# A change to a kernel

A Trainium2 kernel in raw Bass. Each change is traced through the code before it is run; then its result is given, and at the end why.

## The inputs

From the reference program:

~~~python
kernel_name = 'mk_xattn_ffn_d1_seqx_r4_41db5a'
~~~

The reference program's inputs, by name, type and shape:

~~~text
x: float32 [8, 256, 256]
ctx_1024: float32 [8, 120, 256]
mask_SxS2_bk1: bool [256, 120]
mask_BxS2_bf0: bool [8, 120]
L0_xattn_Wq: float32 [256, 256]
L0_xattn_bq: float32 [256]
L0_xattn_Wk: float32 [256, 256]
L0_xattn_bk: float32 [256]
L0_xattn_Wv: float32 [256, 256]
L0_xattn_bv: float32 [256]
L0_xattn_Wo: float32 [256, 256]
L0_xattn_bo: float32 [256]
L0_ffn_router_w: float32 [256, 8]
L0_ffn_router_b: float32 [8]
L0_ffn_expert_w: float32 [8, 256, 256]
L0_ffn_expert_b: float32 [8, 256]
~~~

## The kernel

This version passes the check below. Parts that the changes do not touch are left out, as marked.

~~~python
from contextlib import ExitStack
import concourse.bass as bass
from concourse import mybir
F32 = mybir.dt.float32
F32R = mybir.dt.float32r
BF16 = mybir.dt.bfloat16
U8 = mybir.dt.uint8
U32 = mybir.dt.uint32
ALU = mybir.AluOpType
ACT = mybir.ActivationFunctionType
AX_X = mybir.AxisListType.X
P = 128
BIG = float(2 ** 100)
EPS = 1e-5
def xattn_moe_kernel(nc, x, ctx_in, attn_mask, key_mask, Wq, bq, Wk, bk, Wv, bv, Wo, bo,
                     router_w, router_b, expert_w, expert_b, out):
    B, T, D = x.shape
    S = ctx_in.shape[1]
    E = router_w.shape[1]
    H = 16
    DK = D // H
    SCALE = 1.0 / float(DK) ** 0.5
    KC = D // P
    TH = T // P
    HC = H // KC
    G = 4
    NF = H // 2
    NM = TH * H // G
    NT = B * TH
    SB = B - 2
    NS = SB * TH
    NB = NS + E - 1
    EP = E // 2
    NU = TH * EP
    HR = 8
    es = ExitStack()
    scr_h = nc.dram_tensor("sorted_h", [NB * P, D], F32).ap()
    scr_y = nc.dram_tensor("sorted_y", [NB * P, D], F32).ap()
    with es:
        def sb(name, shape, dt=F32):
            return es.enter_context(nc.sbuf_tensor(name, shape, dt))
        def sem(name):
            return es.enter_context(nc.semaphore(name))
# ... lines 44 to 66 left out
        XR = B
# ... lines 68 to 91 left out
        PR = 4
# ... lines 93 to 146 left out
        ps = [es.enter_context(nc.psum_tensor(f"ps{i}", [P, 512], F32)) for i in range(8)]
        TR, PJ, OV = ps[0], ps[1], ps[7]
        MX = [ps[2], ps[3]]
        ST = [ps[4], ps[5]]
        RT = ps[6]
# ... lines 152 to 155 left out
        WB = [MX[0], MX[1], ST[0], ST[1]]
        S_ = {}
        def s(name):
            if name not in S_:
                S_[name] = sem(name)
            return S_[name]
# ... lines 162 to 170 left out
        ITER = range(-2, B + 2)
        MAXIMA = [[0, 1], [2], [3], [4], [5], [6], [7], []]
        def hidden_buf(b):
            return (xH, xL) if b == B - 1 else (hH, hL)
        UB = [OV, ST[0], ST[1]] + [OV] * (NU - 3) + [(OV, PJ, TR)[n % 3] for n in range(NU)]
        def unit(u):
            b, n = SB + u // NU, u % NU
            return b, n // TH, n % TH, UB[u]
        TURN = [MX[0][:, 0:D], MX[1][:, 0:D]]
        PROD = [ST[0][:, 0:D], ST[1][:, 0:D]]
        @block.sync
        def _(sp):
            def load(b):
                sp.dma_start(xr[:, b, :, :], x[b].rearrange("(h p) d -> p h d", p=P)).then_inc(s(f"d_x{b}"), 16)
                if b >= 2:
                    sp.wait_ge(s("p_cT"), b - 1)
                sp.dma_start(ctxs[:, b % 2, :], ctx_in[b]).then_inc(s(f"d_c{b % 2}"), 16)
                if b >= 2:
                    sp.wait_ge(s("v_tb"), b - 1)
                sp.dma_start(kp8[:, b % 2, :], key_mask[b].partition_broadcast(P)).then_inc(s(f"d_k{b % 2}"), 16)
# ... lines 191 to 208 left out
            sp.wait_ge(s("g_e"), EP)
            sp.dma_start(e_nat[:, :, :], expert_w.rearrange("e (k p) d -> k p e d", p=P)[1]).then_inc(s("d_e"), 16)
            for b in range(4, B):
                load(b)
            def load_block(j):
                if j >= HR:
                    sp.wait_ge(s("p_bT"), j - HR + 1)
                sp.dma_start(hb[:, j % HR, :], scr_h[j * P:(j + 1) * P, :]).then_inc(s(f"d_hb{j % HR}"), 16)
            def store_block(j):
                sp.wait_ge(s("a_y"), j + 1)
                sp.dma_start(scr_y[j * P:(j + 1) * P, :], yb[:, j % HR, :]).then_inc(s(f"d_ys{j % HR}"), 16)
            sp.wait_ge(s("g_e"), KC * EP)
            sp.wait_ge(s("d_sc"), 16 * NS)
            for j in range(HR):
                load_block(j)
            for j in range(NB):
                if j + HR < NB:
                    load_block(j + HR)
                store_block(j)
            for t in list(range(NS, NT)) + list(range(NS)):
                if t < NS:
                    sp.wait_ge(s("v_fin"), t + 1)
                else:
                    sp.wait_ge(s("v_dn"), (t // TH - SB) * NU + (EP - 1) * TH + t % TH + 1)
                sp.dma_start(out[t // TH, (t % TH) * P:(t % TH + 1) * P, :], xr[:, t // TH, t % TH, :]).then_inc(s("d_out"), 16)
            sp.wait_ge(s("d_out"), 16 * NT)
        @block.gpsimd
        def _(pool):
            c = s("c_pool")
            pool.memset(identf[:, :], 0.0).then_inc(c, 1)
            pool.memset(identb[:, :], 0.0).then_inc(c, 1)
            pool.memset(sel[:, :, :], 0.0).then_inc(c, 1)
            pool.memset(ind[:, :], 1.0).then_inc(c, 1)
            pool.memset(mhalf[:, :], -0.5).then_inc(c, 1)
            pool.iota(iota8[:, :], pattern=[[1, E]], base=0, channel_multiplier=0,
                      allow_small_or_imprecise_dtypes=True).then_inc(c, 1)
            pool.memset(utri[:, :], 1.0).then_inc(c, 1)
            pool.memset(tri8[:, :, :], 1.0).then_inc(c, 1)
            pool.memset(onesb[:, :], 1.0).then_inc(c, 1)
            pool.iota(j128[:, :], pattern=[[P, NS]], base=0, channel_multiplier=0,
                      allow_small_or_imprecise_dtypes=True).then_inc(c, 1)
            pool.iota(jblk[:, :], pattern=[[1, NB]], base=0, channel_multiplier=0,
                      allow_small_or_imprecise_dtypes=True).then_inc(c, 1)
            pool.wait_ge(c, 11)
            for m in (identf, identb):
                pool.affine_select(out=m[:, :], in_=m[:, :], compare_op=ALU.not_equal, fill=1.0,
                                   base=0, pattern=[[-1, P]], channel_multiplier=1).then_inc(c, 1)
            pool.affine_select(out=sel[:, :, :], in_=sel[:, :, :], compare_op=ALU.not_equal, fill=1.0,
                               base=0, pattern=[[0, HC], [-1, S]], channel_multiplier=1).then_inc(c, 1)
            pool.affine_select(out=ind[:, :], in_=ind[:, :], compare_op=ALU.is_ge, fill=0.0,
                               base=0, pattern=[[-DK, HC]], channel_multiplier=1).then_inc(c, 1)
            pool.wait_ge(c, 15)
            pool.affine_select(out=sel[:, :, :], in_=sel[:, :, :], compare_op=ALU.not_equal, fill=1.0,
                               base=-S, pattern=[[-1, HC], [0, S]], channel_multiplier=1).then_inc(c, 1)
            pool.affine_select(out=ind[:, :], in_=ind[:, :], compare_op=ALU.is_ge, fill=0.0,
                               base=DK - 1, pattern=[[DK, HC]], channel_multiplier=-1).then_inc(c, 1)
            pool.affine_select(out=utri[:, :], in_=utri[:, :], compare_op=ALU.is_gt, fill=0.0,
                               base=0, pattern=[[1, P]], channel_multiplier=-1).then_inc(c, 1)
            pool.affine_select(out=tri8[:, :, :], in_=tri8[:, :, :], compare_op=ALU.is_gt, fill=0.0,
                               base=0, pattern=[[1, E], [-1, E]], channel_multiplier=0).then_inc(c, 1)
            def rsqrt1(b):
                pool.wait_ge(s("v_ve1"), b + 1)
                if b >= 1:
                    pool.wait_ge(s("v_xn"), b)
                pool.tensor_tensor(rs1[:, :], ve1[:, :], mhalf[:, :], ALU.pow).then_inc(s("g_r1"), 1)
            def add_bo(b):
                pool.wait_ge(s("v_xn"), b + 1)
                pool.tensor_tensor(xr[:, b, :, :], xr[:, b, :, :], bo_b[:, :].unsqueeze(1).to_broadcast([P, TH, D]),
                                   ALU.add).then_inc(s("g_xbo"), 1)
            def rsqrt2(b):
                pool.wait_ge(s("v_ve2"), b + 1)
                if b >= 1:
                    pool.wait_ge(s("v_hn"), b)
                pool.tensor_tensor(rs2[:, :], ve2[:, :], mhalf[:, :], ALU.pow).then_inc(s("g_r2"), 1)
            def scatter():
                pool.wait_ge(s("v_idx"), 1)
                pool.wait_ge(s("d_z"), 16)
                for t in range(NS):
                    pool.indirect_dma_start(scr_h, bass.IndirectOffsetOnAxis(ap=slot[:, t:t + 1], axis=0),
                                            hn[:, t, :], None).then_inc(s("d_sc"), 16)
            def gather():
                for i in range(HR):
                    pool.wait_ge(s(f"d_ys{i}"), 16 * len([j for j in range(NB) if j % HR == i]))
                for t in range(NS):
                    pool.indirect_dma_start(gy[:, t, :], None, scr_y,
                                            bass.IndirectOffsetOnAxis(ap=slot[:, t:t + 1], axis=0)).then_inc(s(f"d_gy{t}"), 16)
            def split_experts(n):
                k, e0 = n // EP, 2 * (n % EP)
                pool.wait_ge(s("d_e"), 16 * (k + 1))
                pool.tensor_copy(eH[:, k, e0:e0 + 2, :], e_nat[:, e0:e0 + 2, :]).then_inc(s("g_eH"), 1)
                pool.wait_ge(s("g_eH"), n + 1)
                pool.tensor_tensor(eL[:, k, e0:e0 + 2, :], e_nat[:, e0:e0 + 2, :],
                                   eH[:, k, e0:e0 + 2, :].bitcast(F32), ALU.subtract).then_inc(s("g_e"), 1)
            rsqrt1(0)
            pool.wait_ge(s("d_bias"), 16 * 8)
            add_bo(0)
            for i in ITER:
                if 0 < i + 2 < B:
                    rsqrt1(i + 2)
                    add_bo(i + 2)
                for n in {-2: [0, 1], -1: [2, 3], 1: [4], 2: [5], 3: [6], 4: [7]}.get(i, []):
                    split_experts(n)
                if 0 <= i - 1 < B:
                    rsqrt2(i - 1)
                if i - 2 == SB - 1:
                    scatter()
            gather()
        DENSE = {B: [[], [0], [1], [2], [], [3], [4], [5]],
                 B + 1: [[6], [7], [8], [9], [10], [11], [12], [13]]}
        SUMS = {B: [[], [], [], [], [], [0, 1, 2, 3], [4], [5]],
                B + 1: [[6], [7], [], [], [8, 9], [10, 11], [12], [13]]}
        STEPS = {B: [[], [], [], [], [], [0, 1, 2], [3, 4, 5], [6, 7, 8]],
                 B + 1: [[9, 10, 11], [12, 13, 14], [15, 16,17], [18, 19], [], [], [], []]}
        def at(table, i, f):
            return table[i][f] if i in table else []
        def left(table, n):
            return range(max(sum(table[B + 1], [])) + 1, n)
        RTb = RT[:, 0:KC * T // 2].bitcast(BF16).rearrange("p (c t) -> p c t", c=KC)
        @block.tensor
        def _(pe):
            pe.wait_ge(s("c_pool"), 19)
            for i in range(4):
                pe.wait_ge(s("d_w"), 64)
                for kin in range(KC):
                    for ko in range(KC):
                        t = pe.transpose(WB[i][:, kin * D + ko * P:kin * D + (ko + 1) * P],
                                         w_nat[:, i, ko, kin * P:(kin + 1) * P], identf[:, :])
                t.then_inc(s("p_w"), 1)
            def three(out_ap, l, r):
                n = 0
                for k in range(KC):
                    for a, c in ((l[0], r[0]), (l[0], r[1]), (l[1], r[0])):
                        n += 1
                        t = pe.matmul(out_ap, a(k), c(k), start=(n == 1), stop=(n == 3 * KC))
                return t
            def turn4(src):
                for k in range(KC):
                    for h in range(TH):
                        t = pe.transpose(TRk[:, k, h * P:(h + 1) * P], src(h, k), identf[:, :])
                return t
            def a_ctx_turn(b):
                pe.wait_ge(s(f"d_c{b % 2}"), 16 * (b // 2 + 1))
                for k in range(KC):
                    t = pe.transpose(TR[:, k * S:(k + 1) * S], ctxs[:, b % 2, k * P:(k + 1) * P], identf[0:S, 0:S])
                t.then_inc(s("p_cT"), 1)
            def a_keys(b):
                pe.wait_ge(s("v_cL"), b + 1)
                for m in range(KC):
                    t = three(PJ[:, m * S:(m + 1) * S],
                              (lambda k: wH[:, 1, k, m * P:(m + 1) * P], lambda k: wL[:, 1, k, m * P:(m + 1) * P]),
                              (lambda k: cH[:, k, :], lambda k: cL[:, k, :]))
                t.then_inc(s("p_k"), 1)
            def a_values(b):
                t = three(TR[0:S, 0:D], (lambda k: cH[:, k, :], lambda k: cL[:, k, :]),
                          (lambda k: wH[:, 2, k, :], lambda k: wL[:, 2, k, :]))
                t.then_inc(s("p_v"), 1)
            def a_x_turn(b):
                pe.wait_ge(s("v_xn"), b + 1)
                turn4(lambda h, k: xn[:, h, k * P:(k + 1) * P]).then_inc(s("p_xT"), 1)
            def a_queries(b):
                pe.wait_ge(s("v_xL"), b + 1)
                for m in range(KC):
                    t = three(PJk[:, m, :],
                              (lambda k: wH[:, 0, k, m * P:(m + 1) * P], lambda k: wL[:, 0, k, m * P:(m + 1) * P]),
                              (lambda k: xH[:, k, :], lambda k: xL[:, k, :]))
                t.then_inc(s("p_q"), 1)
            def mx(b, i):
                h, c, q = i // 4, (i // 2) % 2, i % 2
                if i == 0:
                    pe.wait_ge(s("a_kb"), b + 1)
                    pe.wait_ge(s("v_tb"), b + 1)
                    pe.wait_ge(s("a_qH"), KC * (b + 1))
                n = NM * b + i
                if n >= 2:
                    pe.wait_ge(s("v_mx"), n - 1)
                o = MX[i % 2][:, 0:G * S]
                hd = c * HC + q * G
                pe.matmul(o, qH[:, b % 3, c, h * P:(h + 1) * P], kbH[:, b % 3, hd:hd + G, :], start=True, stop=False)
                pe.matmul(o, identb[:, :], tb[:, b % 2, h, 0, 0:S].unsqueeze(1).to_broadcast([P, G, S]),
                          start=False, stop=True).then_inc(s("p_mx"), 1)
            def turn_bias(b):
                pe.wait_ge(s("v_mx"), NM * (b + 1))
                pe.wait_ge(s("a_tb"), b + 1)
                for c in range(KC):
                    for h in range(TH):
                        t = pe.transpose(RTb[:, c, h * P:(h + 1) * P], tb[:, b % 2, h, c, :], identb[:, :])
                t.then_inc(s("p_T"), 1)
            def st(b, f):
                n = NF * b + f
                if f == 0:
                    pe.wait_ge(s("a_T"), b + 1)
                    pe.wait_ge(s("v_kbL"), b + 1)
                    pe.wait_ge(s("v_qL"), b + 1)
                if n >= 2:
                    pe.wait_ge(s("a_exp"), n - 1)
                for j in range(2):
                    hd = 2 * f + j
                    c = hd // HC
                    o = ST[f % 2][0:S, j * T:(j + 1) * T]
                    pe.matmul(o, kbH[:, b % 3, hd, :], qH[:, b % 3, c, :], start=True, stop=False)
                    pe.matmul(o, kbL[:, b % 2, hd, :], qH[:, b % 3, c, :], start=False, stop=False)
                    pe.matmul(o, kbH[:, b % 3, hd, :], qL[:, b % 3, c, :], start=False, stop=False)
                    t = pe.matmul(o, sel[:, hd % HC, :], tT[:, b % 2, c, :], start=False, stop=True)
                t.then_inc(s("p_st"), 1)
            def pv(b, g):
                pe.wait_ge(s("a_exp"), NF * b + 2 * g + 2)
                pe.wait_ge(s("v_va"), b + 1)
                if g % 2 == 0 and (b or g):
                    pe.wait_ge(s("a_ov"), 2 * b + g // 2)
                for j in range(G):
                    hd = G * g + j
                    t = pe.matmul(OVg[32 * j:32 * j + 32, g % 2, :], va[:, b % 3, hd, :, :],
                                  pr[:, (hd // 2) % PR, hd % 2, :], start=True, stop=True)
                t.then_inc(s("p_pv"), 1)
            def c_out_turn(b):
                pe.wait_ge(s("a_ov"), 2 * b + 2)
                for h, bank in enumerate((TR, PJ)):
                    if h == 0:
                        read("v_va", b + 3)
                        read("v_hL", b - 1)
                    else:
                        read("v_kL", b + 3)
                    for g in range(H // G):
                        t = pe.transpose(bank[:, g * P:(g + 1) * P], ou[:, g, h * P:(h + 1) * P], identf[:, :])
                    t.then_inc(s("p_ot"), 1)
            def c_norm_turn(b):
                pe.wait_ge(s("v_on"), TH * (b + 1))
                turn4(lambda h, k: on[:, h, k * P:(k + 1) * P]).then_inc(s("p_on"), 1)
            def c_project(b):
                pe.wait_ge(s("v_onL"), b + 1)
                for h in range(TH):
                    t = three(PJk[:, h, :],
                              (lambda k: oH[:, k, h * P:(h + 1) * P], lambda k: oL[:, k, h * P:(h + 1) * P]),
                              (lambda k: wH[:, 3, k, :], lambda k: wL[:, 3, k, :]))
                t.then_inc(s("p_op"), 1)
            def c_hidden_turn(b):
                pe.wait_ge(s("v_hn"), b + 1)
                turn4(lambda h, k: hn[:, TH * b + h, k * P:(k + 1) * P]).then_inc(s("p_hT"), 1)
            def c_logits(b):
                pe.wait_ge(s("v_hL"), b + 1)
                hi, lo = hidden_buf(b)
                t = three(RT[0:E, 0:T], (lambda k: rH[:, k, :], lambda k: rL[:, k, :]),
                          (lambda k: hi[:, k, :], lambda k: lo[:, k, :]))
                t.then_inc(s("p_lg"), 1)
            def r_turn(b):
                pe.wait_ge(s("a_lg"), b + 1)
                for h in range(TH):
                    t = pe.transpose(RT[:, h * E:(h + 1) * E], lgT[:, h * P:(h + 1) * P], identf[0:E, 0:E])
                t.then_inc(s("p_lt"), 1)
            def r_gates_turn(b):
                pe.wait_ge(s("v_dsp"), b + 1)
                for h in range(TH):
                    t = pe.transpose(RT[0:E, h * P:(h + 1) * P], dsp[:, b % 2, h, :], identf[:, :])
                t.then_inc(s("p_dT"), 1)
            def r_bias(b):
                for h in range(TH):
                    t = pe.matmul(RTk[:, h, :], dT[:, h * P:(h + 1) * P], eb[:, :], start=True, stop=True)
                t.then_inc(s("p_bs"), 1)
            def r_ranks():
                n = NS * E
                pe.matmul(RT[:, 0:n], utri[:, :], oh[:, 0:NS, :], start=True, stop=False)
                pe.matmul(RT[:, 0:n], onesb[:, :], cum[:, 0:NS, :], start=False, stop=True)
                pe.matmul(RT[:, n:n + E], onesb[:, :], cum[:, NS, :], start=True, stop=True).then_inc(s("p_rk"), 1)
            experts = {}
            def load_experts(js):
                for j in js:
                    if j == 0:
                        pe.wait_ge(s("v_be"), 1)
                    if j < NB:
                        experts[j] = pe.value_load(be[0:1, j:j + 1], min_val=0, max_val=E - 1)
            def block_step(j):
                if j < NB:
                    pe.wait_ge(s(f"d_hb{j % HR}"), 16 * (j // HR + 1))
                    if j >= 2:
                        pe.wait_ge(s("v_bL"), j - 1)
                    for k in range(KC):
                        t = pe.transpose(TURN[j % 2][:, k * P:(k + 1) * P], hb[:, j % HR, k * P:(k + 1) * P], identf[:, :])
                    t.then_inc(s("p_bT"), 1)
                if j >= 1:
                    m = j - 1
                    e = experts.pop(m)
                    pe.wait_ge(s("v_bL"), m + 1)
                    if m == 0:
                        pe.wait_ge(s("v_dn"), 3)
                    if m >= 2:
                        pe.wait_ge(s("a_y"), m - 1)
                    three(PROD[m % 2].rearrange("p (o d) -> p o d", o=1),
                          (lambda k: bH[:, m % 2, k, :], lambda k: bL[:, m % 2, k, :]),
                          (lambda k: eH[:, k, bass.ds(e, 1), :], lambda k: eL[:, k, bass.ds(e, 1), :])).then_inc(s("p_by"), 1)
            def dense_unit(u):
                b, p, h, bank = unit(u)
                if u == 0:
                    pe.wait_ge(s("g_e"), KC * EP)
                if u % NU == 0:
                    pe.wait_ge(s("v_hL"), b + 1)
                if u == 0:
                    pe.wait_ge(s("a_exp"), NF * B)
                    pe.wait_ge(s("a_ov"), 2 * B)
                if bank is PJ:
                    pe.wait_ge(s("v_x1"), B)
                if bank is TR:
                    pe.wait_ge(s("v_hL"), B)
                before = [w for w in range(u) if UB[w] is bank]
                if before:
                    pe.wait_ge(s("v_dn"), before[-1] + 1)
                hi, lo = hidden_buf(b)
                three(bank[:, :].rearrange("p (e d) -> p e d", e=2),
                      (lambda k: hi[:, k, h * P:(h + 1) * P], lambda k: lo[:, k, h * P:(h + 1) * P]),
                      (lambda k: eH[:, k, 2 * p:2 * p + 2, :], lambda k: eL[:, k, 2 * p:2 * p + 2, :])).then_inc(s("p_dn"), 1)
            def read(name, b, per=1):
                if 0 <= b < B:
                    pe.wait_ge(s(name), per * (b + 1))
            a_ctx_turn(0)
            for i in ITER:
                A, M, C, R = i + 2, i + 1, i - 1, i - 2
                isA, isM, isS, isC, isR = (0 <= n < B for n in (A, M, i, C, R))
                for f in range(NF):
                    if isS and f:
                        st(i, f)
                    if f == 6 and i + 3 < B:
                        read("v_onL", C)
                        read("v_xL", A)
                        a_ctx_turn(i + 3)
                    if isM:
                        for n in MAXIMA[f]:
                            mx(M, n)
                    if f == 3 and isA:
                        read("v_va", A)
                        if isC:
                            pe.wait_ge(s("v_on"), TH * C + 1)
                        a_x_turn(A)
                    if f == 0:
                        if isC:
                            pv(C, 3)
                        if isA:
                            read("v_x1", R)
                            read("v_qL", M)
                            if i == -2:
                                pe.wait_ge(s("v_w"), 4)
                            a_keys(A)
                        if isS:
                            st(i, f)
                    if f == 1:
                        if isA:
                            read("v_hL", R)
                            a_values(A)
                        if isR:
                            read("a_T", i)
                            read("v_acc", R - 1)
                            if R == 0:
                                pe.wait_ge(s("v_r"), 1)
                            c_logits(R)
                    if f == 2:
                        if isC:
                            c_out_turn(C)
                        if isR:
                            r_turn(R)
                    if f == 3 and isS:
                        pv(i, 0)
                    if f == 4:
                        if isC:
                            read("v_xL", A)
                            c_norm_turn(C)
                        if isA:
                            read("v_kL", A)
                            a_queries(A)
                    if f == 5:
                        if isS:
                            pv(i, 1)
                        if isC:
                            read("v_qL", A)
                            c_project(C)
                        if R == SB - 1:
                            pe.wait_ge(s("v_dsp"), R + 1)
                            r_ranks()
                            pe.wait_ge(s("v_rk"), 1)
                        if isR:
                            r_gates_turn(R)
                    if f == 6:
                        if isR:
                            pe.wait_ge(s("a_dT"), R + 1)
                            r_bias(R)
                    if f == 7:
                        if isM:
                            read("v_acc", R)
                            turn_bias(M)
                        if isS:
                            pv(i, 2)
                        if isC:
                            read("v_cL", i + 3)
                            c_hidden_turn(C)
                    for u in at(DENSE, i, f):
                        dense_unit(u)
                    load_experts(at(STEPS, i, f))
                    for j in at(STEPS, i, f):
                        block_step(j)
            for j in left(STEPS, NB + 1):
                block_step(j)
            for u in left(DENSE, 2 * NU):
                dense_unit(u)
        @block.scalar
        def _(act):
            for i in range(4):
                act.wait_ge(s("p_w"), i + 1)
                act.activation(wH[:, i, :, :], WB[i][:, :], ACT.Copy).then_inc(s("a_w"), 1)
            def block_part(j):
                if j < NB:
                    act.wait_ge(s("p_bT"), j + 1)
                    if j >= 2:
                        act.wait_ge(s("p_by"), j - 1)
                    act.activation(bH[:, j % 2, :, :], TURN[j % 2], ACT.Copy).then_inc(s("a_bH"), 1)
                if j >= 1:
                    m = j - 1
                    act.wait_ge(s("p_by"), m + 1)
                    if m == 0:
                        act.wait_ge(s("p_pv"), 4 * B)
                    if m >= HR:
                        act.wait_ge(s(f"d_ys{m % HR}"), 16 * (m // HR))
                    act.activation(yb[:, m % HR, :], PROD[m % 2], ACT.Copy).then_inc(s("a_y"), 1)
            def exp(b, f):
                n = NF * b + f
                act.wait_ge(s("p_st"), n + 1)
                if n >= PR:
                    act.wait_ge(s("p_pv"), (n - PR) // 2 + 1)
                act.activation(pr[:, f % PR, :, :], ST[f % 2][0:S, :], ACT.Exp, scale=SCALE).then_inc(s("a_exp"), 1)
            def out_copy(b, half):
                act.wait_ge(s("p_pv"), 4 * b + 2 * half + 2)
                if b >= 1:
                    act.wait_ge(s("p_ot"), TH * b)
                act.activation(ou[:, 2 * half:2 * half + 2, :], OVg, ACT.Copy).then_inc(s("a_ov"), 1)
            def ctx_high(b):
                act.wait_ge(s("p_cT"), b + 1)
                if b >= 1:
                    act.wait_ge(s("p_v"), b)
                act.activation(cH[:, :, :], TR[:, 0:KC * S], ACT.Copy).then_inc(s("a_cH"), 1)
            def keys_high(b):
                act.wait_ge(s("p_k"), b + 1)
                if b >= 1:
                    act.wait_ge(s("v_kL"), b)
                    act.wait_ge(s("a_kb"), b)
                for m in range(KC):
                    act.activation(kH[:, m, :], PJ[:, m * S:(m + 1) * S], ACT.Identity,
                                   bias=bk_c[:, m:m + 1]).then_inc(s("a_kH"), 1)
            def keys_masked(b, n0, n1):
                if n0 == 0:
                    act.wait_ge(s("a_kH"), KC * (b + 1))
                    if b >= 3:
                        act.wait_ge(s("p_st"), NF * (b - 2))
                for h in range(n0, n1):
                    a = act.activation(kbH[:, b % 3, h, :], kH[:, h // HC, :].bitcast(F32), ACT.Copy,
                                       scale=ind[:, h % HC:h % HC + 1])
                if n1 == H:
                    a.then_inc(s("a_kb"), 1)
            def x_high(b):
                act.wait_ge(s("p_xT"), b + 1)
                if b >= 1:
                    act.wait_ge(s("p_q"), b)
                act.activation(xH[:, :, :], TR[:, :], ACT.Copy).then_inc(s("a_xH"), 1)
            def queries_high(b):
                act.wait_ge(s("p_q"), b + 1)
                for m in range(KC):
                    act.activation(qH[:, b % 3, m, :], PJk[:, m, :], ACT.Identity,
                                   bias=bq_c[:, m:m + 1]).then_inc(s("a_qH"), 1)
            def gate_exp(b):
                act.wait_ge(s("v_lc"), b + 1)
                act.activation(le[:, :, :], lc[:, :, :], ACT.Exp).then_inc(s("a_le"), 1)
            def norm_high(b):
                act.wait_ge(s("p_on"), b + 1)
                if b >= 1:
                    act.wait_ge(s("p_op"), b)
                act.activation(oH[:, :, :], TR[:, :], ACT.Copy).then_inc(s("a_onH"), 1)
            def hidden_high(b):
                act.wait_ge(s("p_hT"), b + 1)
                if b >= 1:
                    act.wait_ge(s("p_lg"), b)
                act.activation(hidden_buf(b)[0][:, :, :], TR[:, :], ACT.Copy).then_inc(s("a_hH"), 1)
            def bias_copy(b):
                act.wait_ge(s("p_T"), b + 1)
                if b >= 2:
                    act.wait_ge(s("p_st"), NF * (b - 1))
                act.activation(tT[:, b % 2, :, :], RTb, ACT.Copy).then_inc(s("a_T"), 1)
            def bias_double(b):
                act.wait_ge(s("v_tb"), b + 1)
                act.activation(tb[:, b % 2, :, 1, 0:S], tb[:, b % 2, :, 0, 0:S], ACT.Copy).then_inc(s("a_tb"), 1)
            def gates_copy(b):
                act.wait_ge(s("p_dT"), b + 1)
                act.activation(dT[:, :], RT[0:E, 0:T], ACT.Copy).then_inc(s("a_dT"), 1)
            def logits_copy(b):
                act.wait_ge(s("p_lg"), b + 1)
                act.activation(lgT[:, :], RT[0:E, 0:T], ACT.Copy).then_inc(s("a_lg"), 1)
            act.wait_ge(s("d_bias"), 16 * 8)
            act.wait_ge(s("c_pool"), 19)
            ctx_high(0)
            EARLY = [0, 0, 6, 10, 13, H, H, H, H]
            MASKED = [0, 0, 3, 6, 9, 12, 15, H, H]
            for i in ITER:
                A, M, C, R = i + 2, i + 1, i - 1, i - 2
                isA, isM, isS, isC, isR = (0 <= n < B for n in (A, M, i, C, R))
                for f in range(NF):
                    if f == 0:
                        if isC:
                            out_copy(C, 1)
                        if isA:
                            keys_high(A)
                    if isS:
                        exp(i, f)
                    if f == 1 and isR:
                        logits_copy(R)
                    if f == 2 and isM:
                        bias_double(M)
                    if f == 3 and isA:
                        x_high(A)
                    if f == 4:
                        if isR:
                            gate_exp(R)
                        if isC:
                            norm_high(C)
                        if isA:
                            queries_high(A)
                    if f == 5:
                        if isS:
                            out_copy(i, 0)
                        if isR:
                            gates_copy(R)
                    if f == 6 and i + 3 < B:
                        ctx_high(i + 3)
                    if f == 7:
# ... lines 736 to 739 left out
                    masked = EARLY if i < 0 else MASKED
                    if isA and masked[f + 1] > masked[f]:
                        keys_masked(A, masked[f], masked[f + 1])
                    for j in at(STEPS, i, f):
                        block_part(j)
                if i == -1:
                    act.activation(rH[:, :, :], r_nat[:, :, :], ACT.Copy).then_inc(s("a_r"), 1)
            for j in left(STEPS, NB + 1):
                block_part(j)
        @block.vector
        def _(v):
            cnt = [0]
            def link(ins):
                cnt[0] += 1
                ins.then_inc(s("dve"), 1)
                v.wait_ge(s("dve"), cnt[0])
# ... lines 756 to 759 left out
            def ln_stats(src, stt, mvt, vet, name):
                for h in range(TH):
                    i = v.bn_stats(stt[:, h, :], src(h))
                link(i)
                for h in range(TH):
                    i = v.bn_aggr(mvt[:, h, :], stt[:, h, :])
                link(i)
                v.tensor_scalar(vet[:, :], mvt[:, :, 1], EPS, None, ALU.add).then_inc(s(name), 1)
            def ln1_stats(b):
                v.wait_ge(s(f"d_x{b}"), 16)
                if b >= 1:
                    v.wait_ge(s("g_r1"), b)
                ln_stats(lambda h: xr[:, b, h, :], st1, mv1, ve1, "v_ve1")
            def ln1_apply(b):
                v.wait_ge(s("g_r1"), b + 1)
                if b >= 1:
                    v.wait_ge(s("p_xT"), b)
                for h in range(TH):
                    i = v.tensor_scalar(xn[:, h, :], xr[:, b, h, :], mv1[:, h, 0:1], rs1[:, h:h + 1],
                                        ALU.subtract, ALU.mult)
                i.then_inc(s("v_xn"), 1)
            def ctx_low(bn):
                v.wait_ge(s("a_cH"), bn + 1)
                v.tensor_tensor(cL[:, :, :], TR[:, 0:KC * S].rearrange("p (k s) -> p k s", k=KC),
                                cH[:, :, :].bitcast(F32), ALU.subtract).then_inc(s("v_cL"), 1)
# ... lines 785 to 797 left out
            def keys_low(bn):
                v.wait_ge(s("v_kL"), bn + 1)
                if bn >= 2:
                    v.wait_ge(s("p_st"), NF * (bn - 1))
                for m in range(KC):
                    i = v.tensor_tensor(kbL[:, bn % 2, m * HC:(m + 1) * HC, :],
                                        kL[:, bn % 2, m, :].unsqueeze(1).to_broadcast([P, HC, S]),
                                        ind[:, :].unsqueeze(2).to_broadcast([P, HC, S]), ALU.mult)
                i.then_inc(s("v_kbL"), 1)
            def mask_bias(bn):
                pn = bn % 2
                v.wait_ge(s(f"d_k{pn}"), 16 * (bn // 2 + 1))
                if bn >= 2:
                    v.wait_ge(s("p_T"), bn - 1)
                v.scalar_tensor_tensor(out=tb[:, pn, :, 0, 0:S],
                                       in0=kp8[:, pn, :].unsqueeze(1).to_broadcast([P, TH, S]),
                                       scalar=-BIG, in1=attnb[:, :, :], op0=ALU.mult, op1=ALU.add).then_inc(s("v_tb"), 1)
            def empty_rows(b):
                v.wait_ge(s("v_mx"), NM * (b + 1))
                link(v.tensor_scalar(mg[:, :], tb[:, b % 2, :, 0, S], BIG / 2, None, ALU.is_lt))
                link(v.reciprocal(mr[:, :], mg[:, :]))
                link(v.tensor_tensor(nanf[:, b % 2, :], mg[:, :], mr[:, :], ALU.mult))
            def x_low(bn):
                v.wait_ge(s("a_xH"), bn + 1)
                v.tensor_tensor(xL[:, :, :], TRk, xH[:, :, :].bitcast(F32), ALU.subtract).then_inc(s("v_xL"), 1)
            def queries_low(bn):
                pn = bn % 3
                v.wait_ge(s("a_qH"), KC * (bn + 1))
                if bn >= 3:
                    v.wait_ge(s("p_st"), NF * (bn - 2))
                for m in range(KC):
                    i = v.scalar_tensor_tensor(out=qL[:, pn, m, :], in0=PJk[:, m, :], scalar=bq_c[:, m:m + 1],
                                               in1=qH[:, pn, m, :].bitcast(F32), op0=ALU.add, op1=ALU.subtract)
                i.then_inc(s("v_qL"), 1)
            def route_logits(b):
                v.wait_ge(s("p_lt"), b + 1)
                link(v.tensor_tensor(lg[:, :, :], RT[:, 0:TH * E].rearrange("p (h e) -> p h e", h=TH),
                                     rb_b[:, :].unsqueeze(1).to_broadcast([P, TH, E]), ALU.add))
                for h in range(TH):
                    i = v.max(mx8[:, h, :], lg[:, h, :])
                link(i)
                v.tensor_tensor(lc[:, :, :], lg[:, :, :], mx8[:, :, 0:1].to_broadcast([P, TH, E]),
                                ALU.subtract).then_inc(s("v_lc"), 1)
                for h in range(TH):
                    i = v.max_index(ix8[:, h, :], mx8[:, h, :], lg[:, h, :])
                link(i)
                link(v.tensor_copy(ixf[:, :], ix8[:, :, 0]))
            def route_choice(b):
                for h in range(TH):
                    i = v.tensor_scalar(oh[:, TH * b + h, :], iota8[:, :], ixf[:, h:h + 1], None, ALU.is_equal)
                link(i)
                if b < SB:
                    for h in range(TH):
                        t = TH * b + h
                        link(v.tensor_tensor(cum[:, t + 1, :], cum[:, t, :], oh[:, t, :], ALU.add))
                v.wait_ge(s("a_le"), b + 1)
                link(v.tensor_reduce(sm[:, :], le[:, :, :], AX_X, ALU.add))
                link(v.reciprocal(gts[:, TH * b:TH * b + TH], sm[:, :]))
                for h in range(TH):
                    i = v.tensor_scalar(dsp[:, b % 2, h, :], oh[:, TH * b + h, :], gts[:, TH * b + h:TH * b + h + 1], None, ALU.mult)
                i.then_inc(s("v_dsp"), 1)
            def add_bias(b):
                v.wait_ge(s("p_bs"), b + 1)
                v.tensor_tensor(xr[:, b, :, :], xr[:, b, :, :], RTk, ALU.add).then_inc(s("v_acc"), 1)
            def ranks_copy():
                v.wait_ge(s("p_rk"), 1)
                v.tensor_copy(tot[:, :], RT[:, NS * E:NS * E + E])
                v.tensor_copy(rk[:, :, :], RT[:, 0:NS * E].rearrange("p (t e) -> p t e", t=NS)).then_inc(s("v_rk"), 1)
            def places():
                v.wait_ge(s("v_rk"), 1)
                link(v.tensor_tensor(cmpn[:, :, :], tot[:, :].unsqueeze(2).to_broadcast([P, E, NS]),
                                     j128[:, :].unsqueeze(1).to_broadcast([P, E, NS]), ALU.is_gt))
                link(v.tensor_reduce(nblk[:, :], cmpn[:, :, :], AX_X, ALU.add))
                link(v.tensor_tensor(trin[:, :, :], tri8[:, :, :], nblk[:, :].unsqueeze(1).to_broadcast([P, E, E]), ALU.mult))
                link(v.tensor_reduce(sbk[:, :], trin[:, :, :], AX_X, ALU.add))
                v.tensor_scalar(base[:, :], sbk[:, :], float(P), None, ALU.mult)
                link(v.tensor_tensor(endb[:, :], sbk[:, :], nblk[:, :], ALU.add))
                link(v.tensor_tensor(rk2[:, :, :], rk[:, :, :], base[:, :].unsqueeze(1).to_broadcast([P, NS, E]), ALU.add))
                link(v.tensor_tensor(rk[:, :, :], rk2[:, :, :], oh[:, 0:NS, :], ALU.mult))
                link(v.tensor_reduce(slotf[:, :], rk[:, :, :], AX_X, ALU.add))
                v.tensor_copy(slot[:, :], slotf[:, :]).then_inc(s("v_idx"), 1)
                link(v.tensor_tensor(cmpb[:, :, :], endb[:, :].unsqueeze(1).to_broadcast([P, NB, E]),
                                     jblk[:, :].unsqueeze(2).to_broadcast([P, NB, E]), ALU.is_le))
                link(v.tensor_reduce(bef[:, :], cmpb[:, :, :], AX_X, ALU.add))
                v.tensor_scalar(be[:, :], bef[:, :], float(E - 1), None, ALU.min).then_inc(s("v_be"), 1)
            def maxima(b, i):
                h, c, q = i // 4, (i // 2) % 2, i % 2
                v.wait_ge(s("p_mx"), NM * b + i + 1)
                v.tensor_reduce(tb[:, b % 2, h, c, S + q * G:S + (q + 1) * G],
                                MX[i % 2][:, 0:G * S].rearrange("p (g s) -> p g s", g=G),
                                AX_X, ALU.max, negate=True).then_inc(s("v_mx"), 1)
            def normalise(b):
                if b >= 1:
                    v.wait_ge(s("p_on"), b)
                o4 = [bank[:, :].rearrange("p (n z d) -> p n z d", n=H, z=2) for bank in (TR, PJ)]
                for h in range(TH):
                    v.wait_ge(s("p_ot"), TH * b + h + 1)
                    i = v.reciprocal(rd[:, h, :], o4[h][:, :, 1, 0])
                link(i)
                for h in range(TH):
                    i = v.tensor_scalar(rdn[:, h, :], rd[:, h, :], nanf[:, b % 2, h:h + 1], None, ALU.mult)
                link(i)
                for h in range(TH):
                    v.tensor_tensor(on[:, h, :].rearrange("p (n d) -> p n d", n=H), o4[h][:, :, 0, :],
                                    rdn[:, h, :].unsqueeze(2).to_broadcast([P, H, DK]),
                                    ALU.mult).then_inc(s("v_on"), 1)
            def norm_low(b):
                v.wait_ge(s("a_onH"), b + 1)
                v.tensor_tensor(oL[:, :, :], TRk, oH[:, :, :].bitcast(F32), ALU.subtract).then_inc(s("v_onL"), 1)
            def residual(b):
                v.wait_ge(s("p_op"), b + 1)
                v.wait_ge(s("g_xbo"), b + 1)
                v.tensor_tensor(xr[:, b, :, :], xr[:, b, :, :], PJk, ALU.add).then_inc(s("v_x1"), 1)
                v.wait_ge(s("v_x1"), b + 1)
                if b >= 1:
                    v.wait_ge(s("g_r2"), b)
                ln_stats(lambda h: xr[:, b, h, :], st2, mv2, ve2, "v_ve2")
            def hidden(b):
                v.wait_ge(s("g_r2"), b + 1)
                for h in range(TH):
                    ins = v.tensor_scalar(hn[:, TH * b + h, :], xr[:, b, h, :], mv2[:, h, 0:1], rs2[:, h:h + 1],
                                          ALU.subtract, ALU.mult)
                ins.then_inc(s("v_hn"), 1)
            def hidden_low(b):
                v.wait_ge(s("a_hH"), b + 1)
                hi, lo = hidden_buf(b)
                v.tensor_tensor(lo[:, :, :], TRk, hi[:, :, :].bitcast(F32), ALU.subtract).then_inc(s("v_hL"), 1)
            def block_part(j):
                if j < NB:
                    v.wait_ge(s("a_bH"), j + 1)
                    v.tensor_tensor(bL[:, j % 2, :, :], TURN[j % 2].rearrange("p (k t) -> p k t", k=KC),
                                    bH[:, j % 2, :, :].bitcast(F32), ALU.subtract).then_inc(s("v_bL"), 1)
            def dense_part(u):
                b, p, h, bank = unit(u)
                v.wait_ge(s("v_dsp"), b + 1)
                v.wait_ge(s("p_dn"), u + 1)
                for e in range(2):
                    i = v.scalar_tensor_tensor(out=xr[:, b, h, :], in0=bank[:, e * D:(e + 1) * D],
                                               scalar=dsp[:, b % 2, h, 2 * p + e:2 * p + e + 1],
                                               in1=xr[:, b, h, :], op0=ALU.mult, op1=ALU.add)
                    if e == 0:
                        link(i)
                i.then_inc(s("v_dn"), 1)
                v.wait_ge(s("v_dn"), u + 1)
            def finish(t):
                v.wait_ge(s(f"d_gy{t}"), 16)
                b, h = t // TH, t % TH
                v.scalar_tensor_tensor(out=xr[:, b, h, :], in0=gy[:, t, :], scalar=gts[:, t:t + 1],
                                       in1=xr[:, b, h, :], op0=ALU.mult, op1=ALU.add).then_inc(s("v_fin"), 1)
            ln1_stats(0)
            for i in range(4):
                v.wait_ge(s("a_w"), i + 1)
                v.tensor_tensor(wL[:, i, :, :], WB[i][:, :].rearrange("p (k d) -> p k d", k=KC),
                                wH[:, i, :, :].bitcast(F32), ALU.subtract).then_inc(s("v_w"), 1)
                if i == 0:
                    ln1_apply(0)
            v.wait_ge(s("d_bias"), 16 * 8)
            link(v.tensor_scalar(attnb[:, :, :], am8[:, :, :], -BIG, None, ALU.mult))
            ctx_low(0)
            for i in ITER:
                A, M, C, R = i + 2, i + 1, i - 1, i - 2
                isA, isM, isS, isC, isR = (0 <= n < B for n in (A, M, i, C, R))
                for f in range(NF):
                    if f == 0 and isR:
                        hidden_low(R)
                    if f == 5 and isA:
                        queries_low(A)
                    if f == 6 and isC:
                        residual(C)
                    if f == 6 and R == SB - 1:
                        places()
                    if isM:
                        for n in MAXIMA[f]:
                            maxima(M, n)
                    if f == 0 and isM:
                        keys_low(M)
                    if f == 1 and isA:
                        keys_values(A)
                        if A:
                            ln1_stats(A)
                    if f == 2:
                        if A and isA:
                            ln1_apply(A)
                        if isC:
                            normalise(C)
                    if f == 3:
                        if isA:
                            x_low(A)
                        if isR:
                            route_logits(R)
                    if f == 4:
                        if isC:
                            norm_low(C)
                        if isR:
                            route_choice(R)
                    if f == (5 if i >= 0 else 2) and isA:
                        mask_bias(A)
                    if f == 5 and R == SB - 1:
                        ranks_copy()
                    if f == 7:
                        if isR:
                            add_bias(R)
                            v.wait_ge(s("v_acc"), R + 1)
                        if i + 3 < B:
                            ctx_low(i + 3)
                        if isC:
                            hidden(C)
                        if isM:
                            empty_rows(M)
                    for u in at(SUMS, i, f):
                        dense_part(u)
                    for j in at(STEPS, i, f):
                        block_part(j)
                if i == -1:
                    v.wait_ge(s("a_r"), 1)
                    v.tensor_tensor(rL[:, :, :], r_nat[:, :, :], rH[:, :, :].bitcast(F32), ALU.subtract).then_inc(s("v_r"), 1)
            for j in left(STEPS, NB + 1):
                block_part(j)
            for u in left(SUMS, 2 * NU):
                dense_part(u)
            for t in range(NS):
                finish(t)
_INS = ['x', 'ctx_1024', 'mask_SxS2_bk1', 'mask_BxS2_bf0', 'L0_xattn_Wq', 'L0_xattn_bq', 'L0_xattn_Wk',
        'L0_xattn_bk', 'L0_xattn_Wv', 'L0_xattn_bv', 'L0_xattn_Wo', 'L0_xattn_bo', 'L0_ffn_router_w',
        'L0_ffn_router_b', 'L0_ffn_expert_w', 'L0_ffn_expert_b']
_OUTS = [((8, 256, 256), 'float32')]
def kernel(**inputs):
    import numpy as _np
    import concourse.bacc as _bacc
    from concourse import mybir as _mybir
    from concourse.bass_utils import run_bass_kernel_spmd as _run
    nc = _bacc.Bacc("TRN2", target_bir_lowering=False, num_devices=1)
    arrays, args = {}, []
    for name in _INS:
        a = _np.ascontiguousarray(inputs[name])
        arrays[f"in_{name}_dram"] = a
        args.append(nc.dram_tensor(f"in_{name}_dram", a.shape, _mybir.dt.from_np(a.dtype), kind="ExternalInput").ap())
    for i, (shape, dtype) in enumerate(_OUTS):
        dt = _mybir.dt.from_np(_np.dtype(dtype))
        args.append(nc.dram_tensor(f"out_{i}_dram", shape, dt, kind="ExternalOutput").ap())
    xattn_moe_kernel(nc, *args)
    r = _run(nc, [arrays], core_ids=[0])
    return r.results[0]["out_0_dram"]
~~~

## The check

Each version is built for the chip and then run in the instruction-level simulator with its race detector on. The run must end, and the outputs must be finite and agree with the reference within bounds. A version can fail by a data race, a semaphore race, a deadlock, NaN or inf, wrong values, a read of memory that it has not written, or a refusal by the build. The simulator fills memory that was never written with NaN and refuses most reads of bytes that still belong to an earlier tile.

## Change 1, to the kernel above

~~~diff
--- before.py
+++ after.py
@@ -316,7 +316,7 @@
         DENSE = {B: [[], [0], [1], [2], [], [3], [4], [5]],
                  B + 1: [[6], [7], [8], [9], [10], [11], [12], [13]]}
         SUMS = {B: [[], [], [], [], [], [0, 1, 2, 3], [4], [5]],
-                B + 1: [[6], [7], [], [], [8, 9], [10, 11], [12], [13]]}
+                B + 1: [[6], [7], [], [], [], [8, 9, 10, 11], [12], [13]]}
         STEPS = {B: [[], [], [], [], [], [0, 1, 2], [3, 4, 5], [6, 7, 8]],
                  B + 1: [[9, 10, 11], [12, 13, 14], [15, 16,17], [18, 19], [], [], [], []]}
         def at(table, i, f):
@@ -960,8 +960,11 @@
                 for f in range(NF):
                     if f == 0 and isR:
                         hidden_low(R)
-                    if f == 5 and isA:
-                        queries_low(A)
+                    if f == 5:
+                        if isA:
+                            queries_low(A)
+                        if isR:
+                            route_choice(R)
                     if f == 6 and isC:
                         residual(C)
                     if f == 6 and R == SB - 1:
@@ -983,13 +986,11 @@
                     if f == 3:
                         if isA:
                             x_low(A)
+                    if f == 4:
+                        if isC:
+                            norm_low(C)
                         if isR:
                             route_logits(R)
-                    if f == 4:
-                        if isC:
-                            norm_low(C)
-                        if isR:
-                            route_choice(R)
                     if f == (5 if i >= 0 else 2) and isA:
                         mask_bias(A)
                     if f == 5 and R == SB - 1:
~~~

### Trace

1. The diff, hunk by hunk.
 - `SUMS[B + 1]` moves dense units 8 and 9 from f=4 to f=5, beside 10 and 11. It touches `xr`, `dsp`, the PSUM banks OV and PJ, and semaphores `v_dsp`, `v_dn` and `p_dn`.
 - At f == 5, `queries_low(A)` is followed by `route_choice(R)`, moved there from f == 4. It touches `oh`, `cum`, `sm`, `gts`, `dsp`, and semaphores `a_le` and `v_dsp`.
 - `route_logits(R)` moves from f == 3, after `x_low(A)`, to f == 4, after `norm_low(C)`. It touches `RT`, `lg`, `mx8`, `lc`, `ix8`, `ixf`, and semaphores `p_lt` and `v_lc`.
 - The tensor and scalar programs are not edited.

2. Constants from the shapes: B=8, T=256, D=256, so TH=2 and KC=2. `DENSE` runs to unit 13 plus leftovers, with `2 * NU` units; `split_experts` covers n 0 to 7 over `KC * EP`, so EP=4 and NU=8. This agrees with `UB` having 16 entries.

3. Hunk 1: does PE wait for a sum that now comes later? The banks are u=8 OV, 9 PJ, 10 TR, 11 OV. Unit 11, issued by PE at f=5 of i=9, waits `v_dn` >= 9, which is unit 8's sum. Vector now gives that sum at the end of its f=5. Ahead of it there, with R=7, Vector runs only `route_choice(7)`; isA and isC are false. That needs `a_le`, whose `gate_exp` needs `v_lc` from f=4. PE's own f=5 `r_gates_turn(7)` needs `v_dsp` 8, which comes from `route_choice` and not from a sum. Unit 10 on TR has no earlier user in `UB`. This hunk adds no cycle.

4. Hunk 2: is `dsp` still written before its readers? `r_gates_turn(R)` at PE's f=5 waits `v_dsp` >= R+1. `c_project(C)` precedes it and waits `v_qL`, given by `queries_low(A)`, which Vector issues ahead of `route_choice`. `ranks_copy` comes later in Vector's f=5 and needs PE's `r_ranks`, which waits `v_dsp` R+1; `route_choice` is already ahead of it. `dense_part` waits `v_dsp` by itself. This order closes.

5. Hunk 3, first trips: for i=-2 to 1, R = i-2 is below 0, so `isR` is false and neither moved call runs. Vector's f=4 is then `norm_low(C)` alone, as before. Those trips are unchanged.

6. Hunk 3 at i=2: A=4, M=3, C=1, R=0, so `isC` and `isR` are both true for the first time. Vector's f=4 is now `maxima(3, 5)`, `norm_low(1)` and then `route_logits(0)`. `norm_low(1)` begins with `v.wait_ge(s("a_onH"), b + 1)`, i.e. `a_onH` >= 2. Who increments it? Only `norm_high`, in the scalar program. At i=1, `norm_high(0)` brought it to 1, and `norm_high(1)` is needed.

7. What lies before `norm_high(1)` on the scalar queue? Its f=4 reads `if isR: gate_exp(R)`, then `if isC: norm_high(C)`. So `gate_exp(0)` comes first, with `act.wait_ge(s("v_lc"), b + 1)`, i.e. `v_lc` >= 1. The wait stands in ScalarE's in-order stream, so `norm_high(1)` cannot issue past it.

8. Can `v_lc` reach 1 from anywhere else? Its one printed increment is `ALU.subtract).then_inc(s("v_lc"), 1)` inside `route_logits`, called once per R. At i=2 that call stands behind `norm_low(1)` in Vector's stream. Before the change it ran at f=3, ahead of the `a_onH` wait. The cycle is therefore: Vector waits `a_onH` 2, Scalar must first pass `v_lc` 1, and Vector must first pass `a_onH` 2.

9. Do the left-out lines change that? Scalar's unseen lines 736 to 739 lie in f == 7, after f=4. `keys_values` is partly left out, but `v_lc` must name its route increment, which is the printed one. Nothing shown breaks the ring.

10. Does something fail before it? Up to i=2 f=3 the only difference is that `route_logits(0)` is missing at f=3. `logits_copy(0)` and `r_turn(0)` do not depend on it, and RT is rewritten only later by `r_gates_turn`, after `v_dsp`. `lc` is read only after `v_lc`. No earlier race or unwritten read appears. Every operand is unchanged, so no build rule is newly touched.

11. Weighing: the first and third kinds of move differ. Hunks 1 and 2 order themselves through `v_dn` and `v_dsp`, but `route_logits` after `norm_low` forms a two-engine wait cycle with `gate_exp` before `norm_high`. It is met on every schedule at i=2, f=4; PE then stalls behind `v_dsp` and `v_onL`. The forecast is a run that never ends.

Verdict before the run: it deadlocks (chance of passing: 2 in 100).

### Result

The version deadlocked.

~~~text
DeadlockException: Deadlock detected!
simulate(): machine quiescent with 14 timeline(s) still parked — deadlock:
  Core 0: DVE waits for ACT, ACT waits for DVE.
  Core 0: DVE is stuck at I-4151 (TensorTensor, kernel.py:906): a_onH (Sem148) is 1 and must be >= 2. ACT I-3381 (Activation, kernel.py:679) would add 1, but comes 2 instructions after I-3378, where ACT is stuck; 6 more instructions would add to it.
  Core 0: ACT is stuck at I-3378 (Activation, kernel.py:674): v_lc (Sem170) is 0 and must be >= 1. DVE I-4158 (TensorTensor, kernel.py:839) would add 1, but comes 4 instructions after I-415
~~~

## Trying a fix

Steps 6 to 8 found this ring: DVE I-4151 is `norm_low(1)`, short of `a_onH` 2; ACT I-3378 is `gate_exp(0)`, short of `v_lc` 1. `norm_high` depends on no routing result, so moving it ahead of `gate_exp` matches Vector's new order and keeps all the moves.

~~~diff
--- before.py
+++ after.py
@@ -720,8 +720,8 @@
                         x_high(A)
                     if f == 4:
+                        if isC:
+                            norm_high(C)
                         if isR:
                             gate_exp(R)
-                        if isC:
-                            norm_high(C)
                         if isA:
                             queries_high(A)
~~~

`norm_high(1)` now needs only `p_on` and `p_op`, so `norm_low(1)` runs, then `route_logits(0)` releases `gate_exp(0)`. `queries_high` follows and `queries_low` stays ahead of `route_choice`. `RT` is rewritten only after `v_dsp`, and unit 11 needs only unit 8's sum. The risk is a fault in late dense or block steps that the early stop hid; the recount of their waits shows no cycle. Chance of passing: 93 in 100.

The patched version passed the check.

The run confirms that the patched version passes the simulator's check; it was not run on a chip. The patch cures the ring and keeps every move of the change. It gives up only the issue of `gate_exp` ahead of `norm_high`. Putting `route_logits` before `norm_low` within Vector's f=4 would be another place to mend, at the cost of part of the new order; no run tested it.

"`norm_high` depends on no routing result" holds for its own waits only. At i=2, `c_norm_turn(1)`, which gives its `p_on`, stands in PE's stream behind `r_turn(0)`, which waits `a_lg`. That wait needs neither moved call, so the cure holds.

## Why change 1 failed

The rule that decides the case is that two in-order streams must not each wait for an increment that the other issues only after its own such wait; the Trainium skill's overview page says that engines run their own instruction streams and synchronize only through semaphores, and its hang page lists unsatisfiable waits as a cause. Before the change, `route_logits(R)` stood at f=3, ahead of `norm_low(C)`, so ScalarE's order was harmless. A chip would hang too (not run).

The trace in hindsight. The forecast was right; steps 6 to 8 decided it.

Step 11 is false in "PE then stalls behind `v_dsp` and `v_onL`": at PE's f=5, `read("v_qL", A)` stands before `c_project` and needs `v_qL` >= 5, which `queries_low(4)` in Vector's blocked f=5 would give; the other two waits come later in PE's stream.

Step 5 is false in "Vector's f=4 is then `norm_low(C)` alone": of i=-2 to 1, `norm_low` runs only at i=1, and `maxima(2, 5)` precedes it there.

Step 9 noted left-out lines; the result settles that doubt. Its "`keys_values` is partly left out" is inexact: no line of that definition is printed, only its call. The patched version keeps the moves cleared in steps 3 and 4, and passes with them.

To carry over. When a call that signals another engine is moved behind a wait in its own stream, check whether the increment for that wait stands, in the other engine's stream, behind a wait on the moved signal, directly or by way of a further engine's stream; test the first trip on which both calls run.
